# Pair-interaction tower: SBUF halving on GpSimd as a fourth reduction path, row doubling by DMA, four-deep transposed operands, and double-buffered tile outputs

A Trainium2 kernel in raw Bass, reviewed for correctness before it was run.

## The reference

~~~python
import numpy as np
import jax
import jax.numpy as jnp
def _softmax(x, axis=-1):
    return jax.nn.softmax(x, axis=axis)
def _gelu(x):
    return jax.nn.gelu(x, approximate=True)
def _silu(x):
    return jax.nn.silu(x)
def _sigmoid(x):
    return jax.nn.sigmoid(x)
def _layernorm(x, axis=-1, eps=1e-05):
    m = jnp.mean(x, axis=axis, keepdims=True)
    v = jnp.var(x, axis=axis, keepdims=True)
    return (x - m) / jnp.sqrt(v + eps)
def _scatter_add(tgt, idx, src, axis=0):
    return tgt.at[idx].add(src)
def _segment_sum(src, seg, n):
    return jax.ops.segment_sum(src, seg, n)
kernel_name = 'mk_dlrm_tower_d1_rec_r8_258692'
def setup_inputs(seed: int=0):
    np.random.seed(seed)
    _w = jnp.asarray
    def _rec_inputs():
        import jax
        import jax.numpy as jnp
        _tk = jax.random.key(seed)
        dense_ctx = jax.random.normal(jax.random.fold_in(_tk, 190), (512, 16), jnp.float32)
        ids = jnp.stack([jax.random.randint(jax.random.fold_in(_tk, 200 + f), (512,), 0, v, jnp.int32) for f, v in enumerate([1000, 1000, 1250, 1250, 12500, 1250, 12500, 125000, 125000, 1250, 1250, 12500, 12500, 1250, 125000, 12500, 1000, 1000, 1000, 12500, 1000, 1250, 1000, 1250, 12500, 12500, 1000, 1250, 1000, 1000, 1000, 1000])], axis=1)
        tbl_0 = 0.05 * jax.random.normal(jax.random.fold_in(_tk, 500 + 0), (1000, 64), jnp.float32)
        tbl_1 = 0.05 * jax.random.normal(jax.random.fold_in(_tk, 500 + 1), (1000, 64), jnp.float32)
        tbl_2 = 0.05 * jax.random.normal(jax.random.fold_in(_tk, 500 + 2), (1250, 64), jnp.float32)
        tbl_3 = 0.05 * jax.random.normal(jax.random.fold_in(_tk, 500 + 3), (1250, 64), jnp.float32)
        tbl_4 = 0.05 * jax.random.normal(jax.random.fold_in(_tk, 500 + 4), (12500, 64), jnp.float32)
        tbl_5 = 0.05 * jax.random.normal(jax.random.fold_in(_tk, 500 + 5), (1250, 64), jnp.float32)
        tbl_6 = 0.05 * jax.random.normal(jax.random.fold_in(_tk, 500 + 6), (12500, 64), jnp.float32)
        tbl_7 = 0.05 * jax.random.normal(jax.random.fold_in(_tk, 500 + 7), (125000, 64), jnp.float32)
        tbl_8 = 0.05 * jax.random.normal(jax.random.fold_in(_tk, 500 + 8), (125000, 64), jnp.float32)
        tbl_9 = 0.05 * jax.random.normal(jax.random.fold_in(_tk, 500 + 9), (1250, 64), jnp.float32)
        tbl_10 = 0.05 * jax.random.normal(jax.random.fold_in(_tk, 500 + 10), (1250, 64), jnp.float32)
        tbl_11 = 0.05 * jax.random.normal(jax.random.fold_in(_tk, 500 + 11), (12500, 64), jnp.float32)
        tbl_12 = 0.05 * jax.random.normal(jax.random.fold_in(_tk, 500 + 12), (12500, 64), jnp.float32)
        tbl_13 = 0.05 * jax.random.normal(jax.random.fold_in(_tk, 500 + 13), (1250, 64), jnp.float32)
        tbl_14 = 0.05 * jax.random.normal(jax.random.fold_in(_tk, 500 + 14), (125000, 64), jnp.float32)
        tbl_15 = 0.05 * jax.random.normal(jax.random.fold_in(_tk, 500 + 15), (12500, 64), jnp.float32)
        tbl_16 = 0.05 * jax.random.normal(jax.random.fold_in(_tk, 500 + 16), (1000, 64), jnp.float32)
        tbl_17 = 0.05 * jax.random.normal(jax.random.fold_in(_tk, 500 + 17), (1000, 64), jnp.float32)
        tbl_18 = 0.05 * jax.random.normal(jax.random.fold_in(_tk, 500 + 18), (1000, 64), jnp.float32)
        tbl_19 = 0.05 * jax.random.normal(jax.random.fold_in(_tk, 500 + 19), (12500, 64), jnp.float32)
        tbl_20 = 0.05 * jax.random.normal(jax.random.fold_in(_tk, 500 + 20), (1000, 64), jnp.float32)
        tbl_21 = 0.05 * jax.random.normal(jax.random.fold_in(_tk, 500 + 21), (1250, 64), jnp.float32)
        tbl_22 = 0.05 * jax.random.normal(jax.random.fold_in(_tk, 500 + 22), (1000, 64), jnp.float32)
        tbl_23 = 0.05 * jax.random.normal(jax.random.fold_in(_tk, 500 + 23), (1250, 64), jnp.float32)
        tbl_24 = 0.05 * jax.random.normal(jax.random.fold_in(_tk, 500 + 24), (12500, 64), jnp.float32)
        tbl_25 = 0.05 * jax.random.normal(jax.random.fold_in(_tk, 500 + 25), (12500, 64), jnp.float32)
        tbl_26 = 0.05 * jax.random.normal(jax.random.fold_in(_tk, 500 + 26), (1000, 64), jnp.float32)
        tbl_27 = 0.05 * jax.random.normal(jax.random.fold_in(_tk, 500 + 27), (1250, 64), jnp.float32)
        tbl_28 = 0.05 * jax.random.normal(jax.random.fold_in(_tk, 500 + 28), (1000, 64), jnp.float32)
        tbl_29 = 0.05 * jax.random.normal(jax.random.fold_in(_tk, 500 + 29), (1000, 64), jnp.float32)
        tbl_30 = 0.05 * jax.random.normal(jax.random.fold_in(_tk, 500 + 30), (1000, 64), jnp.float32)
        tbl_31 = 0.05 * jax.random.normal(jax.random.fold_in(_tk, 500 + 31), (1000, 64), jnp.float32)
        _rk = jax.random.fold_in(_tk, 7)
        W_top1 = 0.0441942 * jax.random.normal(jax.random.fold_in(_tk, 801), (512, 512), jnp.float32)
        W_top2 = 0.0441942 * jax.random.normal(jax.random.fold_in(_tk, 802), (512, 256), jnp.float32)
        W_top3 = 0.0625 * jax.random.normal(jax.random.fold_in(_tk, 803), (256, 1), jnp.float32)
        b_top1 = jnp.zeros((512,), jnp.float32)
        b_top2 = jnp.zeros((256,), jnp.float32)
        return (dense_ctx, ids, tbl_0, tbl_1, tbl_2, tbl_3, tbl_4, tbl_5, tbl_6, tbl_7, tbl_8, tbl_9, tbl_10, tbl_11, tbl_12, tbl_13, tbl_14, tbl_15, tbl_16, tbl_17, tbl_18, tbl_19, tbl_20, tbl_21, tbl_22, tbl_23, tbl_24, tbl_25, tbl_26, tbl_27, tbl_28, tbl_29, tbl_30, tbl_31, W_top1, b_top1, W_top2, b_top2, W_top3)
    dense_ctx, ids, tbl_0, tbl_1, tbl_2, tbl_3, tbl_4, tbl_5, tbl_6, tbl_7, tbl_8, tbl_9, tbl_10, tbl_11, tbl_12, tbl_13, tbl_14, tbl_15, tbl_16, tbl_17, tbl_18, tbl_19, tbl_20, tbl_21, tbl_22, tbl_23, tbl_24, tbl_25, tbl_26, tbl_27, tbl_28, tbl_29, tbl_30, tbl_31, W_top1, b_top1, W_top2, b_top2, W_top3 = _rec_inputs()
    def _L0_rec_setup():
        import jax, jax.numpy as jnp
        import numpy as np
        B = 256
        NUM_FIELDS = 32
        EMBED = 64
        P = NUM_FIELDS * (NUM_FIELDS - 1) // 2
        _ROW, _COL = np.triu_indices(NUM_FIELDS, k=1)
        ROW_IDX = jnp.asarray(_ROW, dtype=jnp.int32)
        COL_IDX = jnp.asarray(_COL, dtype=jnp.int32)
        key = jax.random.key(seed)
        k1, k2 = jax.random.split(key)
        emb_inputs = jax.random.normal(k1, (B, NUM_FIELDS, EMBED), dtype=jnp.float32)
        fan_in = P * EMBED
        fan_out = EMBED
        std = float(np.sqrt(2.0 / (fan_in + fan_out)))
        kernel = jax.random.normal(k2, (EMBED, P, EMBED), dtype=jnp.float32) * std
        return {'emb_inputs': emb_inputs, 'kernel': kernel}
    _L0_rec_all = _L0_rec_setup()
    _L0_rec_in = {k: v for k, v in _L0_rec_all.items() if k in ('kernel',)}
    del _L0_rec_all
    return {'dense_ctx': dense_ctx, 'ids': ids, 'tbl_0': tbl_0, 'tbl_1': tbl_1, 'tbl_2': tbl_2, 'tbl_3': tbl_3, 'tbl_4': tbl_4, 'tbl_5': tbl_5, 'tbl_6': tbl_6, 'tbl_7': tbl_7, 'tbl_8': tbl_8, 'tbl_9': tbl_9, 'tbl_10': tbl_10, 'tbl_11': tbl_11, 'tbl_12': tbl_12, 'tbl_13': tbl_13, 'tbl_14': tbl_14, 'tbl_15': tbl_15, 'tbl_16': tbl_16, 'tbl_17': tbl_17, 'tbl_18': tbl_18, 'tbl_19': tbl_19, 'tbl_20': tbl_20, 'tbl_21': tbl_21, 'tbl_22': tbl_22, 'tbl_23': tbl_23, 'tbl_24': tbl_24, 'tbl_25': tbl_25, 'tbl_26': tbl_26, 'tbl_27': tbl_27, 'tbl_28': tbl_28, 'tbl_29': tbl_29, 'tbl_30': tbl_30, 'tbl_31': tbl_31, 'W_top1': W_top1, 'b_top1': b_top1, 'W_top2': W_top2, 'b_top2': b_top2, 'W_top3': W_top3, 'L0_rec_kernel': _L0_rec_in['kernel']}
def reference(dense_ctx, ids, tbl_0, tbl_1, tbl_2, tbl_3, tbl_4, tbl_5, tbl_6, tbl_7, tbl_8, tbl_9, tbl_10, tbl_11, tbl_12, tbl_13, tbl_14, tbl_15, tbl_16, tbl_17, tbl_18, tbl_19, tbl_20, tbl_21, tbl_22, tbl_23, tbl_24, tbl_25, tbl_26, tbl_27, tbl_28, tbl_29, tbl_30, tbl_31, W_top1, b_top1, W_top2, b_top2, W_top3, L0_rec_kernel):
    import jax
    import jax.numpy as jnp
    def _L0_rec_ref(emb_inputs, kernel):
        import jax, jax.numpy as jnp
        import numpy as np
        B = 256
        NUM_FIELDS = 32
        EMBED = 64
        P = NUM_FIELDS * (NUM_FIELDS - 1) // 2
        _ROW, _COL = np.triu_indices(NUM_FIELDS, k=1)
        ROW_IDX = jnp.asarray(_ROW, dtype=jnp.int32)
        COL_IDX = jnp.asarray(_COL, dtype=jnp.int32)
        p = emb_inputs[:, ROW_IDX]
        q = emb_inputs[:, COL_IDX]
        return jnp.einsum('bne,hne,bnh->bn', p, kernel, q)
    e = jnp.stack([tbl_0[ids[:, 0]], tbl_1[ids[:, 1]], tbl_2[ids[:, 2]], tbl_3[ids[:, 3]], tbl_4[ids[:, 4]], tbl_5[ids[:, 5]], tbl_6[ids[:, 6]], tbl_7[ids[:, 7]], tbl_8[ids[:, 8]], tbl_9[ids[:, 9]], tbl_10[ids[:, 10]], tbl_11[ids[:, 11]], tbl_12[ids[:, 12]], tbl_13[ids[:, 13]], tbl_14[ids[:, 14]], tbl_15[ids[:, 15]], tbl_16[ids[:, 16]], tbl_17[ids[:, 17]], tbl_18[ids[:, 18]], tbl_19[ids[:, 19]], tbl_20[ids[:, 20]], tbl_21[ids[:, 21]], tbl_22[ids[:, 22]], tbl_23[ids[:, 23]], tbl_24[ids[:, 24]], tbl_25[ids[:, 25]], tbl_26[ids[:, 26]], tbl_27[ids[:, 27]], tbl_28[ids[:, 28]], tbl_29[ids[:, 29]], tbl_30[ids[:, 30]], tbl_31[ids[:, 31]]], axis=1)
    z = _L0_rec_ref(e, L0_rec_kernel)
    z = z.reshape(z.shape[0], -1)
    h = jnp.concatenate([z, dense_ctx], axis=1)
    h = jnp.maximum(h @ W_top1 + b_top1, 0.0)
    h = jnp.maximum(h @ W_top2 + b_top2, 0.0)
    y = h @ W_top3
    return y
_drawn_inputs = setup_inputs
def setup_inputs(seed=0):
    import zlib
    import numpy as np
    out = dict(_drawn_inputs(seed))
    spreads = {'b_top1': (0.0, 0.1), 'b_top2': (0.0, 0.1)}
    factors = {'tbl_0': 8.0,
     'tbl_1': 8.0,
     'tbl_2': 8.0,
     'tbl_3': 8.0,
     'tbl_4': 8.0,
     'tbl_5': 8.0,
     'tbl_6': 8.0,
     'tbl_7': 8.0,
     'tbl_8': 8.0,
     'tbl_9': 8.0,
     'tbl_10': 8.0,
     'tbl_11': 8.0,
     'tbl_12': 8.0,
     'tbl_13': 8.0,
     'tbl_14': 8.0,
     'tbl_15': 8.0,
     'tbl_16': 8.0,
     'tbl_17': 8.0,
     'tbl_18': 8.0,
     'tbl_19': 8.0,
     'tbl_20': 8.0,
     'tbl_21': 8.0,
     'tbl_22': 8.0,
     'tbl_23': 8.0,
     'tbl_24': 8.0,
     'tbl_25': 8.0,
     'tbl_26': 8.0,
     'tbl_27': 8.0,
     'tbl_28': 8.0,
     'tbl_29': 8.0,
     'tbl_30': 8.0,
     'tbl_31': 8.0,
     'L0_rec_kernel': 8.0}
    for name, (base, spread) in spreads.items():
        noise = np.random.default_rng([zlib.crc32(name.encode()), seed]).standard_normal(out[name].shape)
        drawn = base * np.exp(spread * noise) if base else spread * noise
        out[name] = jnp.asarray(drawn.astype(out[name].dtype))
    for name, factor in factors.items():
        out[name] = (out[name] * factor).astype(out[name].dtype)
    return out
~~~

## The kernel before

This version passed the check below.

~~~python
from contextlib import ExitStack
import concourse.bass as bass
from concourse import mybir
FP32 = mybir.dt.float32
FP32R = mybir.dt.float32r
INT32 = mybir.dt.int32
ALU = mybir.AluOpType
ACT = mybir.ActivationFunctionType
AX_X = mybir.AxisListType.X
P = 128
FIELDS = 32
EMB = 64
NPAIR = FIELDS * (FIELDS - 1) // 2
GROUP = 4
NGROUP = FIELDS // GROUP
KCOLS = NPAIR * EMB
KCHUNK = 16
CW = KCOLS // KCHUNK
HW = CW // 2
BANK = 512
PIECE = 2 * BANK
SLOTS = 3
PRODS = 6
RAWS = 3
PART = 8
def pair_column(i, j):
    return j * (j - 1) // 2 + i
def plan_pieces():
    pieces = [[(1, 0, 1), (2, 0, 2), (3, 0, 3)], [(4, 0, 4), (5, 0, 5)], [(6, 0, 6), (7, 0, 7)]]
    for j in range(8, FIELDS):
        pieces.append([(j, 0, min(j, 16))])
        if j > 16:
            pieces.append([(j, 16, j)])
    return pieces
def plan_reductions(pieces, last_tile):
    load = {"V": 0.0, "A": 0.0, "T": 0.0}
    kinds = []
    for k, piece in enumerate(pieces):
        n = sum(i1 - i0 for _, i0, i1 in piece)
        load["V"] += 0.0667 * n + 0.068 * len(piece) + 0.09
        load["T"] += 0.056 * n + 0.12
        load["A"] += 0.12
        cost = {"V": 0.0667 * n + 0.068, "A": 0.24 * n, "T": 0.11 * n}
        can = ["V", "A"] + (["T"] if n >= 12 else [])
        if last_tile and k >= len(pieces) - 3:
            can = ["V"]
        best = min(can, key=lambda e: load[e] + cost[e])
        load[best] += cost[best]
        if best == "T":
            load["V"] += 0.2
        kinds.append(best)
    return kinds
def dlrm_tower(nc, dense, ids, tables, k_raw, w1, b1, w2, b2, w3, ident_in, y_out):
    TILES = ids.shape[1]
    D1 = w1.shape[2]
    D2 = w2.shape[2]
    A1, A2 = w1.shape[1], w2.shape[1]
    M1, M2 = D1 // P, D2 // P
    NDENSE = dense.shape[2]
    pieces = plan_pieces()
    NP = len(pieces)
    kinds = [plan_reductions(pieces, t == TILES - 1) for t in range(TILES)]
    width = [sum(i1 - i0 for _, i0, i1 in piece) for piece in pieces]
    col0 = [pair_column(piece[0][1], piece[0][0]) for piece in pieces]
    group_of = [piece[0][0] // GROUP for piece in pieces]
    first_piece = [group_of.index(g) for g in range(NGROUP)]
    chunk_of = [-(-(col0[k] + width[k]) * EMB // CW) - 1 for k in range(NP)]
    def count(kind, t, k):
        n = sum(kinds[s].count(kind) for s in range(t))
        return n + kinds[t][:k + 1].count(kind)
    with ExitStack() as ctx:
        def sb(name, shape, dt=FP32):
            return ctx.enter_context(nc.sbuf_tensor(name, shape, dt))
        def psum(name, shape):
            return ctx.enter_context(nc.psum_tensor(name, shape, FP32))
        def sem(name):
            return ctx.enter_context(nc.semaphore(name))
        ksplit = sb("ksplit", [P, KCOLS], FP32R)
        early = sb("early", [P, max(RAWS * HW, A1 * D1 + A2 * D2)])
        kraw = early[:, 0:RAWS * HW].rearrange("p (s n) -> p s n", s=RAWS)
        w1_sb = early[:, 0:A1 * D1].rearrange("p (a m) -> p a m", a=A1)
        w2_sb = early[:, A1 * D1:A1 * D1 + A2 * D2].rearrange("p (a m) -> p a m", a=A2)
        ids_sb = sb("ids_sb", [P, TILES, FIELDS], INT32)
        emb = sb("emb", [P, 2, FIELDS, EMB])
        twice = sb("twice", [P, 2, GROUP, 2, EMB])
        qhi = sb("qhi", [P, 2, GROUP * P], FP32R)
        qlo = sb("qlo", [P, 2, GROUP * P], FP32R)
        prod = sb("prod", [P, PRODS, PIECE])
        z = sb("z", [P, TILES, D1])
        ident = sb("ident", [P, P])
        w3_sb = sb("w3_sb", [P, M2])
        b1_sb = sb("b1_sb", [P, M1])
        b2_sb = sb("b2_sb", [P, M2])
        act_t = sb("act_t", [P, D1])
        h1_t = sb("h1_t", [P, D1])
        h2_t = sb("h2_t", [P, D2])
        y_sb = sb("y_sb", [1, TILES * P])
        ps_t = psum("ps_t", [P, SLOTS, PIECE])
        ps_q = psum("ps_q", [P, GROUP * P])
        ps_m = psum("ps_m", [P, BANK])
        ids_in = sem("ids_in")
        ident_sem = sem("ident_sem")
        weights_in = sem("weights_in")
        dense_in = sem("dense_in")
        raw_in = [sem(f"raw_in{s}") for s in range(RAWS)]
        emb_in = [[sem(f"emb_in{b}_{g}") for g in range(NGROUP)] for b in range(2)]
        khi_done = sem("khi_done")
        klo_done = sem("klo_done")
        twice_done = sem("twice_done")
        turned = sem("turned")
        qhi_done = sem("qhi_done")
        qlo_done = sem("qlo_done")
        pairs_done = sem("pairs_done")
        mult_done = sem("mult_done")
        vsum_done = sem("vsum_done")
        asum_done = sem("asum_done")
        tsum_done = sem("tsum_done")
        tfinal_done = sem("tfinal_done")
        tower_mm = sem("tower_mm")
        tower_act = sem("tower_act")
        y_stored = sem("y_stored")
        TOWER = 4
        TOWER_AT = [6, 9, 12, 15]
        T_LAG = 3
        F_LAG = 4
        def side_steps(t, k):
            steps = []
            if t < TILES and k - T_LAG >= 0 and kinds[t][k - T_LAG] == "T":
                steps.append(("T", t, k - T_LAG))
            if t > 0 and k < T_LAG and kinds[t - 1][NP + k - T_LAG] == "T":
                steps.append(("T", t - 1, NP + k - T_LAG))
            if t > 0 and k in TOWER_AT:
                steps.append(("M", t - 1, TOWER_AT.index(k)))
            return steps
        users = [u for t in range(TILES + 1) for k in range(NP if t < TILES else TOWER_AT[-1] + 1)
                 for u in side_steps(t, k)]
        assert len(set(users)) == len(users)
        def wait_ps_m_free(pe, user):
            n = users.index(user)
            if n == 0:
                return
            kind, t, k = users[n - 1]
            if kind == "T":
                pe.wait_ge(tfinal_done, count("T", t, k))
            else:
                pe.wait_ge(tower_act, t * TOWER + k + 1)
        K_AHEAD = 4
        def chunks_at(k):
            if k < 0:
                return range(0, K_AHEAD)
            return range(K_AHEAD + k, K_AHEAD + k + 1) if K_AHEAD + k < KCHUNK else range(0)
        block = ctx.enter_context(nc.Block())
        @block.sync
        def _(sp):
            sp.dma_start(ids_sb[:], ids).then_inc(ids_in, 16)
            for c in range(KCHUNK):
                if c >= RAWS:
                    sp.wait_ge(klo_done, c - RAWS + 1)
                sp.dma_start(kraw[:, c % RAWS, :], k_raw[c]).then_inc(raw_in[c % RAWS], 16)
                if c == 0:
                    sp.dma_start(ident[:], ident_in).then_inc(ident_sem, 16)
            sp.dma_start(z[:, :, NPAIR:NPAIR + NDENSE], dense).then_inc(dense_in, 16)
            sp.wait_ge(klo_done, KCHUNK)
            sp.dma_start(w1_sb, w1).then_inc(weights_in, 16)
            sp.dma_start(w2_sb, w2).then_inc(weights_in, 16)
            sp.dma_start(w3_sb[:], w3).then_inc(weights_in, 16)
            sp.dma_start(b1_sb[:], b1).then_inc(weights_in, 16)
            sp.dma_start(b2_sb[:], b2).then_inc(weights_in, 16)
            sp.wait_ge(tower_act, TILES * TOWER)
            sp.dma_start(y_out, y_sb[:]).then_inc(y_stored, 16)
            sp.wait_ge(y_stored, 16)
        @block.gpsimd
        def _(pool):
            pool.wait_ge(ids_in, 16)
            for t in range(TILES):
                if t >= 2:
                    pool.wait_ge(mult_done, (t - 1) * NP)
                for f in range(FIELDS):
                    pool.indirect_dma_start(
                        emb[:, t % 2, f, :], None, tables[f],
                        bass.IndirectOffsetOnAxis(ap=ids_sb[:, t, f:f + 1], axis=0),
                    ).then_inc(emb_in[t % 2][f // GROUP], 16)
        def wait_emb(eng, t, g):
            eng.wait_ge(emb_in[t % 2][g], 16 * GROUP * (t // 2 + 1))
        @block.scalar
        def _(act):
            def split_chunk(c):
                act.wait_ge(raw_in[c % RAWS], 16 * (c // RAWS + 1))
                for half in range(2):
                    o = c * CW + half * HW
                    rows = slice(half * 64, half * 64 + 64)
                    last = act.activation(ksplit[rows, o:o + HW], kraw[rows, c % RAWS, :], ACT.Copy)
                last.then_inc(khi_done, 1)
            def double_rows(n):
                t, g = divmod(n, NGROUP)
                wait_emb(act, t, g)
                if n >= 2:
                    act.wait_ge(turned, n - 1)
                src = emb[:, t % 2, GROUP * g:GROUP * (g + 1), :]
                act.activation(twice[:, n % 2], src.unsqueeze(2).broadcast_to([P, GROUP, 2, EMB]),
                               ACT.Copy).then_inc(twice_done, 1)
            def high_q(n):
                t, g = divmod(n, NGROUP)
                act.wait_ge(turned, n + 1)
                if n >= 2:
                    s, h = divmod(n - 2, NGROUP)
                    act.wait_ge(pairs_done, s * NP + (first_piece[h + 1] if h + 1 < NGROUP else NP))
                act.activation(qhi[:, n % 2], ps_q[:], ACT.Copy).then_inc(qhi_done, 1)
            def tower(t, step):
                act.wait_ge(tower_mm, t * TOWER + step + 1)
                if step == 0:
                    last = act.activation(act_t[:], ps_m[:], ACT.Copy)
                elif step == 1:
                    act.wait_ge(weights_in, 80)
                    for m in range(M1):
                        last = act.activation(h1_t[:, m * P:(m + 1) * P], ps_m[:, m * P:(m + 1) * P],
                                              ACT.Relu, bias=b1_sb[:, m:m + 1])
                elif step == 2:
                    for m in range(M2):
                        last = act.activation(h2_t[:, m * P:(m + 1) * P], ps_m[:, m * P:(m + 1) * P],
                                              ACT.Relu, bias=b2_sb[:, m:m + 1])
                else:
                    last = act.activation(y_sb[:, t * P:(t + 1) * P], ps_m[0:1, 0:P], ACT.Copy)
                last.then_inc(tower_act, 1)
            def sum_piece(t, k):
                act.wait_ge(mult_done, t * NP + k + 1)
                for c in range(width[k]):
                    src = prod[:, (t * NP + k) % PRODS, c * EMB:(c + 1) * EMB]
                    last = act.activation(src, src, ACT.Copy, accum_out=z[:, t, col0[k] + c:col0[k] + c + 1])
                last.then_inc(asum_done, 1)
            for c in chunks_at(-1):
                split_chunk(c)
            double_rows(0)
            high_q(0)
            for t in range(TILES):
                for k in range(NP):
                    g = group_of[k]
                    n = t * NGROUP + g + 1
                    if t > 0 and k in TOWER_AT:
                        tower(t - 1, TOWER_AT.index(k))
                    if k == first_piece[g] and n < TILES * NGROUP:
                        double_rows(n)
                    if k == first_piece[g] and n < TILES * NGROUP:
                        high_q(n)
                    if t == 0:
                        for c in chunks_at(k):
                            split_chunk(c)
                    if kinds[t][k] == "A":
                        sum_piece(t, k)
            for step in range(TOWER):
                tower(TILES - 1, step)
        @block.vector
        def _(dve):
            def split_chunk(c):
                dve.wait_ge(khi_done, c + 1)
                for half in range(2):
                    o = c * CW + half * HW
                    rows = slice(half * 64, half * 64 + 64)
                    other = slice(64 - half * 64, 128 - half * 64)
                    last = dve.tensor_tensor(ksplit[other, o:o + HW], kraw[rows, c % RAWS, :],
                                             ksplit[rows, o:o + HW], ALU.subtract)
                last.then_inc(klo_done, 1)
            def low_q(n):
                dve.wait_ge(qhi_done, n + 1)
                dve.tensor_tensor(qlo[:, n % 2], ps_q[:], qhi[:, n % 2], ALU.subtract).then_inc(qlo_done, 1)
            def multiply(t, k):
                n = t * NP + k
                if n >= PRODS:
                    s, h = divmod(n - PRODS, NP)
                    done = {"V": vsum_done, "A": asum_done, "T": tsum_done}[kinds[s][h]]
                    dve.wait_ge(done, count(kinds[s][h], s, h))
                dve.wait_ge(pairs_done, n + 1)
                o = 0
                for j, i0, i1 in pieces[k]:
                    w = (i1 - i0) * EMB
                    last = dve.tensor_tensor(
                        prod[:, n % PRODS, o:o + w], ps_t[:, n % SLOTS, o:o + w],
                        emb[:, t % 2, i0:i1, :].rearrange("p i e -> p (i e)"), ALU.mult)
                    o += w
                last.then_inc(mult_done, 1)
            def sum_piece(t, k):
                dve.wait_ge(mult_done, t * NP + k + 1)
                src = prod[:, (t * NP + k) % PRODS, 0:width[k] * EMB].rearrange("p (n e) -> p n e", e=EMB)
                dve.tensor_reduce(z[:, t, col0[k]:col0[k] + width[k]], src, AX_X, ALU.add).then_inc(vsum_done, 1)
            def finish_sum(t, k):
                dve.wait_ge(tsum_done, count("T", t, k))
                src = ps_m[:, 0:width[k] * PART].rearrange("p (n r) -> p n r", r=PART)
                dve.tensor_reduce(z[:, t, col0[k]:col0[k] + width[k]], src, AX_X, ALU.add).then_inc(tfinal_done, 1)
            for c in chunks_at(-1):
                split_chunk(c)
            low_q(0)
            for t in range(TILES):
                for k in range(NP):
                    multiply(t, k)
                    if t == 0:
                        for c in chunks_at(k):
                            split_chunk(c)
                    for lag, kind, do in ((1, "V", sum_piece), (F_LAG, "T", finish_sum)):
                        s, h = divmod(t * NP + k - lag, NP)
                        if s >= 0 and kinds[s][h] == kind:
                            do(s, h)
                    g = group_of[k]
                    n = t * NGROUP + g + 1
                    if k == first_piece[g] and n < TILES * NGROUP:
                        low_q(n)
            t = TILES - 1
            for lag, kind, do in ((F_LAG, "T", finish_sum), (1, "V", sum_piece)):
                for h in range(NP - lag, NP):
                    if kinds[t][h] == kind:
                        do(t, h)
        @block.tensor
        def _(pe):
            def turn(n):
                pe.wait_ge(twice_done, n + 1)
                if n >= 1:
                    pe.wait_ge(qlo_done, n)
                for f in range(GROUP):
                    last = pe.transpose(ps_q[:, f * P:(f + 1) * P],
                                        twice[:, n % 2, f].rearrange("p a e -> p (a e)"), ident[:])
                last.then_inc(turned, 1)
            def bilinear(t, k):
                n = t * NP + k
                if k == first_piece[group_of[k]]:
                    pe.wait_ge(qlo_done, t * NGROUP + group_of[k] + 1)
                if t == 0:
                    pe.wait_ge(klo_done, chunk_of[k] + 1)
                if n >= SLOTS:
                    pe.wait_ge(mult_done, n - SLOTS + 1)
                q = (t * NGROUP + group_of[k]) % 2
                o = 0
                for j, i0, i1 in pieces[k]:
                    f = j % GROUP
                    i = i0
                    while i < i1:
                        w = min((i1 - i) * EMB, BANK - o % BANK)
                        src = pair_column(i, j) * EMB
                        dst = ps_t[:, n % SLOTS, o:o + w]
                        pe.matmul(dst, qhi[:, q, f * P:(f + 1) * P], ksplit[:, src:src + w],
                                  start=True, stop=False)
                        last = pe.matmul(dst, qlo[:, q, f * P:(f + 1) * P], ksplit[:, src:src + w],
                                         start=False, stop=True)
                        o += w
                        i += w // EMB
                last.then_inc(pairs_done, 1)
            def sum_piece(t, k):
                wait_ps_m_free(pe, ("T", t, k))
                pe.wait_ge(mult_done, t * NP + k + 1)
                w = width[k]
                src = prod[:, (t * NP + k) % PRODS, 0:w * EMB].rearrange("p (n s r) -> p s n r", n=w, r=PART)
                dst = ps_m[:, 0:w * PART].rearrange("p (n r) -> p n r", r=PART)
                for s in range(EMB // PART):
                    last = pe.matmul(dst, ident[:], src[:, s], start=(s == 0), stop=(s == EMB // PART - 1))
                last.then_inc(tsum_done, 1)
            def tower(t, step):
                wait_ps_m_free(pe, ("M", t, step))
                if step == 0:
                    pe.wait_ge(vsum_done, count("V", t, NP - 1))
                    pe.wait_ge(asum_done, count("A", t, NP - 1))
                    pe.wait_ge(tfinal_done, count("T", t, NP - 1))
                    pe.wait_ge(dense_in, 16)
                    for a in range(A1):
                        last = pe.transpose(ps_m[:, a * P:(a + 1) * P], z[:, t, a * P:(a + 1) * P], ident[:])
                elif step == 1:
                    pe.wait_ge(weights_in, 80)
                    pe.wait_ge(tower_act, t * TOWER + step)
                    for m in range(M1):
                        for a in range(A1):
                            last = pe.matmul(ps_m[:, m * P:(m + 1) * P], w1_sb[:, a, m * P:(m + 1) * P],
                                             act_t[:, a * P:(a + 1) * P], start=(a == 0), stop=(a == A1 - 1))
                elif step == 2:
                    pe.wait_ge(tower_act, t * TOWER + step)
                    for m in range(M2):
                        for a in range(A2):
                            last = pe.matmul(ps_m[:, m * P:(m + 1) * P], w2_sb[:, a, m * P:(m + 1) * P],
                                             h1_t[:, a * P:(a + 1) * P], start=(a == 0), stop=(a == A2 - 1))
                else:
                    pe.wait_ge(tower_act, t * TOWER + step)
                    for a in range(M2):
                        last = pe.matmul(ps_m[0:1, 0:P], w3_sb[:, a:a + 1], h2_t[:, a * P:(a + 1) * P],
                                         start=(a == 0), stop=(a == M2 - 1))
                last.then_inc(tower_mm, 1)
            def side(t, k):
                for kind, s, what in side_steps(t, k):
                    (sum_piece if kind == "T" else tower)(s, what)
            pe.wait_ge(ident_sem, 16)
            turn(0)
            for t in range(TILES):
                for k in range(NP):
                    bilinear(t, k)
                    g = group_of[k]
                    n = t * NGROUP + g + 1
                    if k == first_piece[g] and n < TILES * NGROUP:
                        turn(n)
                    side(t, k)
            for k in range(TOWER_AT[-1] + 1):
                side(TILES, k)
def kernel(dense_ctx, ids, W_top1, b_top1, W_top2, b_top2, W_top3, L0_rec_kernel, **tbls):
    import numpy as np
    import concourse.bacc as bacc
    from concourse.bass_utils import run_bass_kernel_spmd
    batch = ids.shape[0]
    tiles = batch // P
    row, col = np.triu_indices(FIELDS, k=1)
    order = np.lexsort((row, col))
    k = np.asarray(L0_rec_kernel)[:, order, :].reshape(EMB, KCHUNK, 2, HW)
    w1 = np.asarray(W_top1)
    w1 = np.concatenate([w1[:NPAIR][order], w1[NPAIR:]], axis=0)
    w2 = np.asarray(W_top2)
    def by_partition(a):
        return np.ascontiguousarray(a.reshape(-1, P, a.shape[1]).transpose(1, 0, 2))
    ins = {
        "dense": by_partition(np.asarray(dense_ctx)),
        "ids": by_partition(np.asarray(ids)),
        **{f"tbl_{f}": np.ascontiguousarray(tbls[f"tbl_{f}"]) for f in range(FIELDS)},
        "k_raw": np.ascontiguousarray(k.transpose(1, 2, 0, 3).reshape(KCHUNK, P, HW)),
        "w1": by_partition(w1),
        "b1": np.ascontiguousarray(np.asarray(b_top1).reshape(-1, P).T),
        "w2": by_partition(w2),
        "b2": np.ascontiguousarray(np.asarray(b_top2).reshape(-1, P).T),
        "w3": np.ascontiguousarray(np.asarray(W_top3).reshape(-1, P).T),
        "identity": np.eye(P, dtype=np.float32),
    }
    nc = bacc.Bacc("TRN2", target_bir_lowering=False, num_devices=1)
    ap = {n: nc.dram_tensor(n, a.shape, mybir.dt.from_np(a.dtype), kind="ExternalInput").ap() for n, a in ins.items()}
    y = nc.dram_tensor("y", (1, batch), FP32, kind="ExternalOutput").ap()
    dlrm_tower(nc, ap["dense"], ap["ids"], [ap[f"tbl_{f}"] for f in range(FIELDS)], ap["k_raw"], ap["w1"], ap["b1"],
               ap["w2"], ap["b2"], ap["w3"], ap["identity"], y)
    out = run_bass_kernel_spmd(nc, [ins], core_ids=[0])
    return out.results[0]["y"].reshape(batch, 1)
~~~

## The change

The change takes load off ScalarE and VectorE. Row doubling moves from a ScalarE copy to two SP-queue DMAs, and some 64-wide sums are first halved three times on GpSimd before a short VectorE reduction. The split operands `qhi` and `qlo` get four slots, so that transposes run well ahead of their first use on a fixed schedule, `TURN_AT`. To pay for the space, `z` and `y_sb` keep two tiles instead of four, `h2_t` is folded into `act_t`, and gathers for the next tile are spread through the current one.

~~~diff
--- before.py
+++ after.py
@@ -21,8 +21,9 @@
 PIECE = 2 * BANK
 SLOTS = 3
 PRODS = 6
 RAWS = 3
+QS = 4
 PART = 8
 def pair_column(i, j):
     return j * (j - 1) // 2 + i
 def plan_pieces():
@@ -31,23 +32,26 @@
         pieces.append([(j, 0, min(j, 16))])
         if j > 16:
             pieces.append([(j, 16, j)])
     return pieces
-def plan_reductions(pieces, last_tile):
-    load = {"V": 0.0, "A": 0.0, "T": 0.0}
+def plan_reductions(pieces, tile, tiles, not_t):
+    load = {"V": 0.0, "A": 0.0, "T": 0.0, "G": 0.0}
     kinds = []
     for k, piece in enumerate(pieces):
         n = sum(i1 - i0 for _, i0, i1 in piece)
-        load["V"] += 0.0667 * n + 0.068 * len(piece) + 0.09
-        load["T"] += 0.056 * n + 0.12
-        load["A"] += 0.12
-        cost = {"V": 0.0667 * n + 0.068, "A": 0.24 * n, "T": 0.11 * n}
-        can = ["V", "A"] + (["T"] if n >= 12 else [])
-        if last_tile and k >= len(pieces) - 3:
+        load["V"] += 0.0667 * n + 0.068 * len(piece) + (0.11 if tile else 0.9)
+        load["T"] += 0.060 * n + 0.22
+        load["A"] += 0.2 if tile else 0.9
+        load["G"] += 0.8
+        cost = {"V": 0.0667 * n + 0.068, "A": 0.24 * n, "T": 0.11 * n, "G": 0.122 * n + 0.3}
+        can = ["V", "A"] + (["T", "G"] if n >= 12 else [])
+        if tile and k in not_t:
+            can.remove("T") if "T" in can else None
+        if tile == tiles - 1 and k >= len(pieces) - 3:
             can = ["V"]
         best = min(can, key=lambda e: load[e] + cost[e])
         load[best] += cost[best]
-        if best == "T":
+        if best in "TG":
             load["V"] += 0.2
         kinds.append(best)
     return kinds
 def dlrm_tower(nc, dense, ids, tables, k_raw, w1, b1, w2, b2, w3, ident_in, y_out):
@@ -56,11 +60,17 @@
     D2 = w2.shape[2]
     A1, A2 = w1.shape[1], w2.shape[1]
     M1, M2 = D1 // P, D2 // P
     NDENSE = dense.shape[2]
+    TOWER = 4
+    TOWER_AT = [6, 9, 12, 15]
+    T_LAG = 3
+    G_LAG = 4
+    F_LAG = 4
+    NOT_T = [at - T_LAG for at in TOWER_AT]
     pieces = plan_pieces()
     NP = len(pieces)
-    kinds = [plan_reductions(pieces, t == TILES - 1) for t in range(TILES)]
+    kinds = [plan_reductions(pieces, t, TILES, NOT_T) for t in range(TILES)]
     width = [sum(i1 - i0 for _, i0, i1 in piece) for piece in pieces]
     col0 = [pair_column(piece[0][1], piece[0][0]) for piece in pieces]
     group_of = [piece[0][0] // GROUP for piece in pieces]
     first_piece = [group_of.index(g) for g in range(NGROUP)]
@@ -82,48 +92,45 @@
         w2_sb = early[:, A1 * D1:A1 * D1 + A2 * D2].rearrange("p (a m) -> p a m", a=A2)
         ids_sb = sb("ids_sb", [P, TILES, FIELDS], INT32)
         emb = sb("emb", [P, 2, FIELDS, EMB])
         twice = sb("twice", [P, 2, GROUP, 2, EMB])
-        qhi = sb("qhi", [P, 2, GROUP * P], FP32R)
-        qlo = sb("qlo", [P, 2, GROUP * P], FP32R)
+        qhi = sb("qhi", [P, QS, GROUP * P], FP32R)
+        qlo = sb("qlo", [P, QS, GROUP * P], FP32R)
         prod = sb("prod", [P, PRODS, PIECE])
-        z = sb("z", [P, TILES, D1])
+        z = sb("z", [P, 2, D1])
         ident = sb("ident", [P, P])
         w3_sb = sb("w3_sb", [P, M2])
         b1_sb = sb("b1_sb", [P, M1])
         b2_sb = sb("b2_sb", [P, M2])
         act_t = sb("act_t", [P, D1])
         h1_t = sb("h1_t", [P, D1])
-        h2_t = sb("h2_t", [P, D2])
-        y_sb = sb("y_sb", [1, TILES * P])
+        y_sb = sb("y_sb", [1, 2, P])
         ps_t = psum("ps_t", [P, SLOTS, PIECE])
         ps_q = psum("ps_q", [P, GROUP * P])
         ps_m = psum("ps_m", [P, BANK])
         ids_in = sem("ids_in")
         ident_sem = sem("ident_sem")
         weights_in = sem("weights_in")
-        dense_in = sem("dense_in")
+        dense_in = [sem(f"dense_in{b}") for b in range(2)]
         raw_in = [sem(f"raw_in{s}") for s in range(RAWS)]
         emb_in = [[sem(f"emb_in{b}_{g}") for g in range(NGROUP)] for b in range(2)]
         khi_done = sem("khi_done")
         klo_done = sem("klo_done")
-        twice_done = sem("twice_done")
+        twice_in = [sem(f"twice_in{b}") for b in range(2)]
         turned = sem("turned")
         qhi_done = sem("qhi_done")
         qlo_done = sem("qlo_done")
         pairs_done = sem("pairs_done")
         mult_done = sem("mult_done")
         vsum_done = sem("vsum_done")
         asum_done = sem("asum_done")
         tsum_done = sem("tsum_done")
+        gsum_step = sem("gsum_step")
         tfinal_done = sem("tfinal_done")
+        gfinal_done = sem("gfinal_done")
         tower_mm = sem("tower_mm")
         tower_act = sem("tower_act")
-        y_stored = sem("y_stored")
-        TOWER = 4
-        TOWER_AT = [6, 9, 12, 15]
-        T_LAG = 3
-        F_LAG = 4
+        y_stored = [sem(f"y_stored{b}") for b in range(2)]
         def side_steps(t, k):
             steps = []
             if t < TILES and k - T_LAG >= 0 and kinds[t][k - T_LAG] == "T":
                 steps.append(("T", t, k - T_LAG))
@@ -148,41 +155,99 @@
         def chunks_at(k):
             if k < 0:
                 return range(0, K_AHEAD)
             return range(K_AHEAD + k, K_AHEAD + k + 1) if K_AHEAD + k < KCHUNK else range(0)
+        def wait_emb(eng, t, g):
+            eng.wait_ge(emb_in[t % 2][g], 16 * GROUP * (t // 2 + 1))
+        TURN_AT = [{0: 1, 2: 2, 5: 3, 9: 4, 14: 5, 20: 6, 27: 7} if t == 0 else
+                   {1: 3, 5: 4, 9: 5, 14: 6, 20: 7} for t in range(TILES)]
+        TURN_AT = [{k: t * NGROUP + g for k, g in at.items()} for t, at in enumerate(TURN_AT)]
+        for t, at in enumerate(TURN_AT):
+            if t + 1 < TILES:
+                at.update({k: (t + 1) * NGROUP + g for k, g in {31: 0, 35: 1, 39: 2}.items()})
+        HALVINGS = (EMB // PART).bit_length() - 1
         block = ctx.enter_context(nc.Block())
         @block.sync
         def _(sp):
-            sp.dma_start(ids_sb[:], ids).then_inc(ids_in, 16)
-            for c in range(KCHUNK):
+            def load_chunk(c):
                 if c >= RAWS:
                     sp.wait_ge(klo_done, c - RAWS + 1)
                 sp.dma_start(kraw[:, c % RAWS, :], k_raw[c]).then_inc(raw_in[c % RAWS], 16)
-                if c == 0:
-                    sp.dma_start(ident[:], ident_in).then_inc(ident_sem, 16)
-            sp.dma_start(z[:, :, NPAIR:NPAIR + NDENSE], dense).then_inc(dense_in, 16)
-            sp.wait_ge(klo_done, KCHUNK)
-            sp.dma_start(w1_sb, w1).then_inc(weights_in, 16)
-            sp.dma_start(w2_sb, w2).then_inc(weights_in, 16)
+            def double_rows(n):
+                t, g = divmod(n, NGROUP)
+                wait_emb(sp, t, g)
+                if n >= 2:
+                    sp.wait_ge(turned, n - 1)
+                src = emb[:, t % 2, GROUP * g:GROUP * (g + 1), :]
+                for copy in range(2):
+                    sp.dma_start(twice[:, n % 2, :, copy, :], src).then_inc(twice_in[n % 2], 16)
+            def load_dense(t):
+                if t >= 2:
+                    sp.wait_ge(tower_mm, (t - 2) * TOWER + 1)
+                sp.dma_start(z[:, t % 2, NPAIR:NPAIR + NDENSE], dense[:, t]).then_inc(dense_in[t % 2], 16)
+            def store_y(t):
+                sp.wait_ge(tower_act, (t + 1) * TOWER)
+                sp.dma_start(y_out[:, t * P:(t + 1) * P], y_sb[:, t % 2, :]).then_inc(y_stored[t % 2], 16)
+            sp.dma_start(ids_sb[:], ids).then_inc(ids_in, 16)
+            for c in range(RAWS):
+                load_chunk(c)
+            sp.dma_start(ident[:], ident_in).then_inc(ident_sem, 16)
             sp.dma_start(w3_sb[:], w3).then_inc(weights_in, 16)
             sp.dma_start(b1_sb[:], b1).then_inc(weights_in, 16)
             sp.dma_start(b2_sb[:], b2).then_inc(weights_in, 16)
-            sp.wait_ge(tower_act, TILES * TOWER)
-            sp.dma_start(y_out, y_sb[:]).then_inc(y_stored, 16)
-            sp.wait_ge(y_stored, 16)
+            load_dense(0)
+            load_dense(1)
+            double_rows(0)
+            load_chunk(RAWS)
+            double_rows(1)
+            for t in range(TILES):
+                for k in range(NP):
+                    if t == 0 and RAWS + 1 + k < KCHUNK:
+                        load_chunk(RAWS + 1 + k)
+                    if t == 0 and RAWS + 1 + k == KCHUNK:
+                        sp.wait_ge(klo_done, KCHUNK)
+                        sp.dma_start(w1_sb, w1).then_inc(weights_in, 16)
+                        sp.dma_start(w2_sb, w2).then_inc(weights_in, 16)
+                    n = TURN_AT[t].get(k + 1)
+                    if n is not None and n < TILES * NGROUP:
+                        double_rows(n)
+                    if t > 0 and k == TOWER_AT[-1] + 1:
+                        store_y(t - 1)
+                    if t >= 1 and t + 1 < TILES and k == TOWER_AT[0] + 1:
+                        load_dense(t + 1)
+            store_y(TILES - 1)
+            sp.wait_ge(y_stored[0], 16 * ((TILES + 1) // 2))
+            sp.wait_ge(y_stored[1], 16 * (TILES // 2))
         @block.gpsimd
         def _(pool):
+            steps = [0]
+            def gather(t, f):
+                if t >= 2 and f == 0:
+                    pool.wait_ge(mult_done, (t - 1) * NP)
+                pool.indirect_dma_start(
+                    emb[:, t % 2, f, :], None, tables[f],
+                    bass.IndirectOffsetOnAxis(ap=ids_sb[:, t, f:f + 1], axis=0),
+                ).then_inc(emb_in[t % 2][f // GROUP], 16)
+            def halve(t, k):
+                pool.wait_ge(mult_done, t * NP + k + 1)
+                v = prod[:, (t * NP + k) % PRODS, 0:width[k] * EMB].rearrange("p (n e) -> p n e", e=EMB)
+                w = EMB // 2
+                while w >= PART:
+                    if w < EMB // 2:
+                        pool.wait_ge(gsum_step, steps[0])
+                    pool.tensor_tensor(v[:, :, 0:w], v[:, :, 0:w], v[:, :, w:2 * w], ALU.add).then_inc(gsum_step, 1)
+                    steps[0] += 1
+                    w //= 2
             pool.wait_ge(ids_in, 16)
+            for f in range(FIELDS):
+                gather(0, f)
             for t in range(TILES):
-                if t >= 2:
-                    pool.wait_ge(mult_done, (t - 1) * NP)
-                for f in range(FIELDS):
-                    pool.indirect_dma_start(
-                        emb[:, t % 2, f, :], None, tables[f],
-                        bass.IndirectOffsetOnAxis(ap=ids_sb[:, t, f:f + 1], axis=0),
-                    ).then_inc(emb_in[t % 2][f // GROUP], 16)
-        def wait_emb(eng, t, g):
-            eng.wait_ge(emb_in[t % 2][g], 16 * GROUP * (t // 2 + 1))
+                for k in range(NP):
+                    if kinds[t][k] == "G":
+                        halve(t, k)
+                    if t + 1 < TILES:
+                        for f in range(k * FIELDS // NP, (k + 1) * FIELDS // NP):
+                            gather(t + 1, f)
         @block.scalar
         def _(act):
             def split_chunk(c):
                 act.wait_ge(raw_in[c % RAWS], 16 * (c // RAWS + 1))
@@ -190,23 +255,15 @@
                     o = c * CW + half * HW
                     rows = slice(half * 64, half * 64 + 64)
                     last = act.activation(ksplit[rows, o:o + HW], kraw[rows, c % RAWS, :], ACT.Copy)
                 last.then_inc(khi_done, 1)
-            def double_rows(n):
-                t, g = divmod(n, NGROUP)
-                wait_emb(act, t, g)
-                if n >= 2:
-                    act.wait_ge(turned, n - 1)
-                src = emb[:, t % 2, GROUP * g:GROUP * (g + 1), :]
-                act.activation(twice[:, n % 2], src.unsqueeze(2).broadcast_to([P, GROUP, 2, EMB]),
-                               ACT.Copy).then_inc(twice_done, 1)
             def high_q(n):
                 t, g = divmod(n, NGROUP)
                 act.wait_ge(turned, n + 1)
-                if n >= 2:
-                    s, h = divmod(n - 2, NGROUP)
+                if n >= QS:
+                    s, h = divmod(n - QS, NGROUP)
                     act.wait_ge(pairs_done, s * NP + (first_piece[h + 1] if h + 1 < NGROUP else NP))
-                act.activation(qhi[:, n % 2], ps_q[:], ACT.Copy).then_inc(qhi_done, 1)
+                act.activation(qhi[:, n % QS], ps_q[:], ACT.Copy).then_inc(qhi_done, 1)
             def tower(t, step):
                 act.wait_ge(tower_mm, t * TOWER + step + 1)
                 if step == 0:
                     last = act.activation(act_t[:], ps_m[:], ACT.Copy)
@@ -216,33 +273,31 @@
                         last = act.activation(h1_t[:, m * P:(m + 1) * P], ps_m[:, m * P:(m + 1) * P],
                                               ACT.Relu, bias=b1_sb[:, m:m + 1])
                 elif step == 2:
                     for m in range(M2):
-                        last = act.activation(h2_t[:, m * P:(m + 1) * P], ps_m[:, m * P:(m + 1) * P],
+                        last = act.activation(act_t[:, m * P:(m + 1) * P], ps_m[:, m * P:(m + 1) * P],
                                               ACT.Relu, bias=b2_sb[:, m:m + 1])
                 else:
-                    last = act.activation(y_sb[:, t * P:(t + 1) * P], ps_m[0:1, 0:P], ACT.Copy)
+                    if t >= 2:
+                        act.wait_ge(y_stored[t % 2], 16 * (t // 2))
+                    last = act.activation(y_sb[:, t % 2, :], ps_m[0:1, 0:P], ACT.Copy)
                 last.then_inc(tower_act, 1)
             def sum_piece(t, k):
                 act.wait_ge(mult_done, t * NP + k + 1)
                 for c in range(width[k]):
                     src = prod[:, (t * NP + k) % PRODS, c * EMB:(c + 1) * EMB]
-                    last = act.activation(src, src, ACT.Copy, accum_out=z[:, t, col0[k] + c:col0[k] + c + 1])
+                    last = act.activation(src, src, ACT.Copy, accum_out=z[:, t % 2, col0[k] + c:col0[k] + c + 1])
                 last.then_inc(asum_done, 1)
             for c in chunks_at(-1):
                 split_chunk(c)
-            double_rows(0)
             high_q(0)
+            high_q(1)
             for t in range(TILES):
                 for k in range(NP):
-                    g = group_of[k]
-                    n = t * NGROUP + g + 1
-                    if t > 0 and k in TOWER_AT:
-                        tower(t - 1, TOWER_AT.index(k))
-                    if k == first_piece[g] and n < TILES * NGROUP:
-                        double_rows(n)
-                    if k == first_piece[g] and n < TILES * NGROUP:
-                        high_q(n)
+                    if k + 1 in TURN_AT[t]:
+                        high_q(TURN_AT[t][k + 1])
+                    if t > 0 and k + 1 in TOWER_AT:
+                        tower(t - 1, TOWER_AT.index(k + 1))
                     if t == 0:
                         for c in chunks_at(k):
                             split_chunk(c)
                     if kinds[t][k] == "A":
@@ -261,14 +316,16 @@
                                              ksplit[rows, o:o + HW], ALU.subtract)
                 last.then_inc(klo_done, 1)
             def low_q(n):
                 dve.wait_ge(qhi_done, n + 1)
-                dve.tensor_tensor(qlo[:, n % 2], ps_q[:], qhi[:, n % 2], ALU.subtract).then_inc(qlo_done, 1)
+                dve.tensor_tensor(qlo[:, n % QS], ps_q[:], qhi[:, n % QS], ALU.subtract).then_inc(qlo_done, 1)
             def multiply(t, k):
                 n = t * NP + k
+                if t >= 2 and k == 0:
+                    dve.wait_ge(tower_mm, (t - 2) * TOWER + 1)
                 if n >= PRODS:
                     s, h = divmod(n - PRODS, NP)
-                    done = {"V": vsum_done, "A": asum_done, "T": tsum_done}[kinds[s][h]]
+                    done = {"V": vsum_done, "A": asum_done, "T": tsum_done, "G": gfinal_done}[kinds[s][h]]
                     dve.wait_ge(done, count(kinds[s][h], s, h))
                 dve.wait_ge(pairs_done, n + 1)
                 o = 0
                 for j, i0, i1 in pieces[k]:
@@ -280,13 +337,18 @@
                 last.then_inc(mult_done, 1)
             def sum_piece(t, k):
                 dve.wait_ge(mult_done, t * NP + k + 1)
                 src = prod[:, (t * NP + k) % PRODS, 0:width[k] * EMB].rearrange("p (n e) -> p n e", e=EMB)
-                dve.tensor_reduce(z[:, t, col0[k]:col0[k] + width[k]], src, AX_X, ALU.add).then_inc(vsum_done, 1)
+                dve.tensor_reduce(z[:, t % 2, col0[k]:col0[k] + width[k]], src, AX_X, ALU.add).then_inc(vsum_done, 1)
             def finish_sum(t, k):
                 dve.wait_ge(tsum_done, count("T", t, k))
                 src = ps_m[:, 0:width[k] * PART].rearrange("p (n r) -> p n r", r=PART)
-                dve.tensor_reduce(z[:, t, col0[k]:col0[k] + width[k]], src, AX_X, ALU.add).then_inc(tfinal_done, 1)
+                dve.tensor_reduce(z[:, t % 2, col0[k]:col0[k] + width[k]], src, AX_X, ALU.add).then_inc(tfinal_done, 1)
+            def finish_halved(t, k):
+                dve.wait_ge(gsum_step, HALVINGS * count("G", t, k))
+                src = prod[:, (t * NP + k) % PRODS, 0:width[k] * EMB].rearrange("p (n e) -> p n e", e=EMB)
+                dve.tensor_reduce(z[:, t % 2, col0[k]:col0[k] + width[k]], src[:, :, 0:PART],
+                                  AX_X, ALU.add).then_inc(gfinal_done, 1)
             for c in chunks_at(-1):
                 split_chunk(c)
             low_q(0)
             for t in range(TILES):
@@ -294,25 +356,23 @@
                     multiply(t, k)
                     if t == 0:
                         for c in chunks_at(k):
                             split_chunk(c)
-                    for lag, kind, do in ((1, "V", sum_piece), (F_LAG, "T", finish_sum)):
+                    for lag, kind, do in ((1, "V", sum_piece), (F_LAG, "T", finish_sum), (G_LAG, "G", finish_halved)):
                         s, h = divmod(t * NP + k - lag, NP)
                         if s >= 0 and kinds[s][h] == kind:
                             do(s, h)
-                    g = group_of[k]
-                    n = t * NGROUP + g + 1
-                    if k == first_piece[g] and n < TILES * NGROUP:
-                        low_q(n)
+                    if k in TURN_AT[t]:
+                        low_q(TURN_AT[t][k])
             t = TILES - 1
-            for lag, kind, do in ((F_LAG, "T", finish_sum), (1, "V", sum_piece)):
+            for lag, kind, do in ((G_LAG, "G", finish_halved), (F_LAG, "T", finish_sum), (1, "V", sum_piece)):
                 for h in range(NP - lag, NP):
                     if kinds[t][h] == kind:
                         do(t, h)
         @block.tensor
         def _(pe):
             def turn(n):
-                pe.wait_ge(twice_done, n + 1)
+                pe.wait_ge(twice_in[n % 2], 32 * (n // 2 + 1))
                 if n >= 1:
                     pe.wait_ge(qlo_done, n)
                 for f in range(GROUP):
                     last = pe.transpose(ps_q[:, f * P:(f + 1) * P],
@@ -325,9 +385,9 @@
                 if t == 0:
                     pe.wait_ge(klo_done, chunk_of[k] + 1)
                 if n >= SLOTS:
                     pe.wait_ge(mult_done, n - SLOTS + 1)
-                q = (t * NGROUP + group_of[k]) % 2
+                q = (t * NGROUP + group_of[k]) % QS
                 o = 0
                 for j, i0, i1 in pieces[k]:
                     f = j % GROUP
                     i = i0
@@ -356,11 +416,12 @@
                 if step == 0:
                     pe.wait_ge(vsum_done, count("V", t, NP - 1))
                     pe.wait_ge(asum_done, count("A", t, NP - 1))
                     pe.wait_ge(tfinal_done, count("T", t, NP - 1))
-                    pe.wait_ge(dense_in, 16)
+                    pe.wait_ge(gfinal_done, count("G", t, NP - 1))
+                    pe.wait_ge(dense_in[t % 2], 16 * (t // 2 + 1))
                     for a in range(A1):
-                        last = pe.transpose(ps_m[:, a * P:(a + 1) * P], z[:, t, a * P:(a + 1) * P], ident[:])
+                        last = pe.transpose(ps_m[:, a * P:(a + 1) * P], z[:, t % 2, a * P:(a + 1) * P], ident[:])
                 elif step == 1:
                     pe.wait_ge(weights_in, 80)
                     pe.wait_ge(tower_act, t * TOWER + step)
                     for m in range(M1):
@@ -375,9 +436,9 @@
                                              h1_t[:, a * P:(a + 1) * P], start=(a == 0), stop=(a == A2 - 1))
                 else:
                     pe.wait_ge(tower_act, t * TOWER + step)
                     for a in range(M2):
-                        last = pe.matmul(ps_m[0:1, 0:P], w3_sb[:, a:a + 1], h2_t[:, a * P:(a + 1) * P],
+                        last = pe.matmul(ps_m[0:1, 0:P], w3_sb[:, a:a + 1], act_t[:, a * P:(a + 1) * P],
                                          start=(a == 0), stop=(a == M2 - 1))
                 last.then_inc(tower_mm, 1)
             def side(t, k):
                 for kind, s, what in side_steps(t, k):
@@ -386,12 +447,10 @@
             turn(0)
             for t in range(TILES):
                 for k in range(NP):
                     bilinear(t, k)
-                    g = group_of[k]
-                    n = t * NGROUP + g + 1
-                    if k == first_piece[g] and n < TILES * NGROUP:
-                        turn(n)
+                    if k in TURN_AT[t]:
+                        turn(TURN_AT[t][k])
                     side(t, k)
             for k in range(TOWER_AT[-1] + 1):
                 side(TILES, k)
 def kernel(dense_ctx, ids, W_top1, b_top1, W_top2, b_top2, W_top3, L0_rec_kernel, **tbls):
~~~

## The check

The check is the build for the chip, then a run in the instruction-level simulator with its race detector on. The run must end, and the outputs must be finite and agree with the reference within bounds. The ways it can end:

A. it passes
B. a data race: two accesses to the same memory (SBUF, PSUM or DRAM) that nothing orders, a PSUM bank conflict among them
C. a semaphore race: a wait that different increments can meet, or an increment or clear that is not ordered with a wait and can change what the wait sees
D. deadlock or hang: instructions wait on each other for ever, whether the build finds the cycle, the simulator stops, or the run times out
E. NaN or inf turns up in an output or on the way
F. wrong values: finite, but they differ from the reference by more than the check allows
G. a read of memory that was never written or still holds another tile's data, or an access out of bounds
H. the build refuses the kernel: no space, an operand or instruction that the hardware rules do not allow, or a check of the builder such as low-precision accumulation
I. the chip stops the program with an error

## The review, before the run

Sizes used: TILES=4, NP=42, first_piece = 0, 1, 3, 7, 11, 18, 26, 34.

**Space.** Per partition: `ksplit` 126976, `early` 12288, `ids_sb` 512, `emb` 16384, `twice` 4096, `qhi`+`qlo` 16384, `prod` 24576, `z` 4096, `ident` 512, `act_t`+`h1_t` 4096, `y_sb` 1024, plus small vectors. The total is about 211,000 bytes. The Trainium skill's SBUF page leaves about 208 KiB (212,992), so it fits with under 2 KiB to spare. PSUM stays at 6+1+1 banks.

**Turn schedule.** PE issues turns 0..31 in order. Each lands before its group's first piece: tile 0 turns group 3 at k=5 for piece 7, and later tiles turn group 3 at k=1. SP and ACT use `k + 1`; position 0 is covered by the explicit `double_rows(1)` and `high_q(1)`.

**`qhi`/`qlo`, four slots.** `high_q(n)` waits for the last bilinear of `n - QS`. Turn 11 (tile 1, k=1) needs `pairs_done` ≥ 42, and turn 10 (k=39) needs 34; PE has issued both by then. `qlo` is covered through `qhi_done`. `ps_q` is protected by `pe.wait_ge(qlo_done, n)`.

**`twice`.** Two DMAs give 32 per n on `twice_in[n % 2]`; PE waits for `32 * (n // 2 + 1)`. SP reuses a slot after `turned` ≥ n-1, so increments from different n cannot mix. The two copies interleave in address but share no bytes.

**`emb`.** `gather(t, 0)` waits for `mult_done` ≥ (t-1)*42, so every multiply of tile t-2 is finished. Those multiplies follow the bilinears and turns, and so the doubling DMAs that read the same buffer. The ranges `k * FIELDS // NP` cover f=0..31 exactly.

**G path.** `halve` runs w=32, 16, 8, three steps, matching `HALVINGS`. The Trainium skill's GPSIMD page warns that consecutive Pool instructions are not a barrier; each dependent step here waits on `gsum_step`. VectorE waits for `HALVINGS * count("G", t, k)`. Slot reuse waits on `gfinal_done`, and lag 4 is below PRODS=6.

**`z`, two slots.** `multiply(t, 0)` waits for `tower_mm` ≥ (t-2)*4+1, after the transposes that read the slot. ScalarE's `accum_out` writes follow through `mult_done`. `load_dense` has the same wait, at tile t, k=7, after PE's k=6 tower step. PE also waits for `gfinal_done` and the right `dense_in`.

**`act_t` as h2.** ScalarE writes it after step 2's matmuls, hence after step 1 has read it. Step 3 waits on `tower_act`.

**`y_sb`.** Tiles 2 and 3 wait for `y_stored[t % 2]` ≥ 16. The final waits are 32 and 32, and each semaphore receives two stores.

**SP order, the deadlock risk.** In tile 0, iteration k loads chunk k+4 and needs `klo_done` ≥ k+2. VectorE gives that at iteration k-3 or in its prologue. `double_rows(n)` needs the gathers of its group and turn n-2. ScalarE's `high_q` at k=p-1 waits for PE position p, which needs multiply p-3; VectorE's chunk wait at p-1 therefore resolves. w1 and w2 overwrite `kraw` only after `klo_done` ≥ 16, and `weights_in` totals 80.

**`ps_m`, the least trusted place.** With a T sum at the same PE position, a tower step would wait for VectorE iteration k+1, whose bilinear PE has not issued. `NOT_T` = 3, 6, 9, 12 removes those pieces for t ≥ 1, and tile 0 has no tower step. A T one position earlier finishes at VectorE iteration k, whose bilinear is already issued. For example, piece 8 is summed at 11, finished at 12, and the tower step at 12 proceeds. ScalarE's tower at k-1 needs no later ScalarE work. The last tile allows only V for pieces 39–41, so no T is left over; piece 38 is covered by the drain loops.

**Numerics.** These are the same fp32 sums in another order. Every `z` column is written, including the 16 dense ones.

The remaining doubts are the thin SBUF margin and how finely the detector compares the interleaved `twice` writes.

A 0.85, B 0.04, C 0.02, D 0.04, E 0.005, F 0.01, G 0.005, H 0.025, I 0.005

Forecast: A

## The result

The version passed the check.

## An earlier try

An earlier version of this change deadlocked:

~~~text
DeadlockException: Deadlock detected!
simulate(): machine quiescent with 10 timeline(s) still parked — deadlock:
  core 0 I-1031: parked on SemWait { wait: SyncWait { sync_type: semaphore, id: 139, ant_name: Some("tower_mm"), wait_mode: sem_ge_imm, wait_value: Some(1), wait_reg: None }, receive_overhead_ns: 8 }
  core 0 I-1033: parked on DeviceAcquire { device: Engine { engine: Activation, component: WAIT_STAGE }, role: OTHER, parts: DeviceParts { mask: 65535, mode: 0 } }
  core 0 I-142: parked on SemWait { wait: SyncWait { sync_type: semaphore, id: 139, ant_name: Some("tower_mm"), wait_mode: sem_ge_imm, wait_value: Some(1), wait_reg: None }, receive_overhead_ns: 0 }
  core 0 I-1952: parked on SemWait { wait: SyncWait { sync_type: semaphore, id: 129, ant_name: Some("qhi_done"), wait_mode: sem_ge_imm, wait_value: Some(13), wait_reg: None }, receive_overhead_ns: 7 }
  core 0 I-1954: parked on DeviceAcquire { device: Engine { engine: DVE, component: WAIT_STAGE }, role: OTHER, parts: DeviceParts { mask: 65535, mode: 0 } }
[cut]
~~~

From that version to this one:

~~~diff
--- before.py
+++ after.py
@@ -33,7 +33,7 @@
         if j > 16:
             pieces.append([(j, 16, j)])
     return pieces
-def plan_reductions(pieces, tile, tiles):
+def plan_reductions(pieces, tile, tiles, not_t):
     load = {"V": 0.0, "A": 0.0, "T": 0.0, "G": 0.0}
     kinds = []
     for k, piece in enumerate(pieces):
@@ -44,6 +44,8 @@
         load["G"] += 0.8
         cost = {"V": 0.0667 * n + 0.068, "A": 0.24 * n, "T": 0.11 * n, "G": 0.122 * n + 0.3}
         can = ["V", "A"] + (["T", "G"] if n >= 12 else [])
+        if tile and k in not_t:
+            can.remove("T") if "T" in can else None
         if tile == tiles - 1 and k >= len(pieces) - 3:
             can = ["V"]
         best = min(can, key=lambda e: load[e] + cost[e])
@@ -59,9 +61,15 @@
     A1, A2 = w1.shape[1], w2.shape[1]
     M1, M2 = D1 // P, D2 // P
     NDENSE = dense.shape[2]
+    TOWER = 4
+    TOWER_AT = [6, 9, 12, 15]
+    T_LAG = 3
+    G_LAG = 4
+    F_LAG = 4
+    NOT_T = [at - T_LAG for at in TOWER_AT]
     pieces = plan_pieces()
     NP = len(pieces)
-    kinds = [plan_reductions(pieces, t, TILES) for t in range(TILES)]
+    kinds = [plan_reductions(pieces, t, TILES, NOT_T) for t in range(TILES)]
     width = [sum(i1 - i0 for _, i0, i1 in piece) for piece in pieces]
     col0 = [pair_column(piece[0][1], piece[0][0]) for piece in pieces]
     group_of = [piece[0][0] // GROUP for piece in pieces]
@@ -122,11 +130,6 @@
         tower_mm = sem("tower_mm")
         tower_act = sem("tower_act")
         y_stored = [sem(f"y_stored{b}") for b in range(2)]
-        TOWER = 4
-        TOWER_AT = [6, 9, 12, 15]
-        T_LAG = 3
-        G_LAG = 4
-        F_LAG = 4
         def side_steps(t, k):
             steps = []
             if t < TILES and k - T_LAG >= 0 and kinds[t][k - T_LAG] == "T":
@@ -290,10 +293,10 @@
             high_q(1)
             for t in range(TILES):
                 for k in range(NP):
-                    if t > 0 and k + 2 in TOWER_AT:
-                        tower(t - 1, TOWER_AT.index(k + 2))
                     if k + 1 in TURN_AT[t]:
                         high_q(TURN_AT[t][k + 1])
+                    if t > 0 and k + 1 in TOWER_AT:
+                        tower(t - 1, TOWER_AT.index(k + 1))
                     if t == 0:
                         for c in chunks_at(k):
                             split_chunk(c)
~~~

## Why

The pass rests in part on the order of waits around `ps_m`, and the earlier try shows how narrow that order is.

**The earlier deadlock.** `qhi_done` value 13 is `low_q(12)`, since it waits for `n + 1`. Turn 12 stands at tile 1, k=5 in `TURN_AT` (8 + 4). `tower_mm` value 1 fits ScalarE's `tower(0, 0)` and SP's `load_dense(2)`. The dump is cut before any TensorE wait, so that link comes from the code.

By hand arithmetic, the planner gives piece 2 of tile 1 (13 pairs) to T: T 3.77, V 4.08, G 4.29, A 5.88. In code order:

- ScalarE, k=4: `tower(0, 0)`, then `high_q(12)`. It waited on TensorE's tower step 0.
- TensorE, k=5: `turn(12)` and the T sum of piece 2. At k=6, tower step 0 waits in `wait_ps_m_free` for that piece's `tfinal_done`.
- VectorE, k=5: `low_q(12)`. At k=6: `finish_sum` of piece 2, which supplies `tfinal_done`. `low_q(12)` waits for `high_q(12)`.

So ScalarE waits for TensorE, TensorE for VectorE, and VectorE for a ScalarE instruction behind the parked one.

**What breaks the cycle.** ScalarE now reaches `high_q(TURN_AT[t][k + 1])` before `tower(t - 1, TOWER_AT.index(k + 1))`. `high_q(12)` stays at k=4 and `tower(0, 0)` moves to k=5. `low_q(12)` then completes, VectorE reaches k=6 (whose bilinear TensorE has already issued), and `finish_sum` frees `ps_m`. The diff moves the tower one step later and also swaps the two lines. By trace either alone would break this cycle; neither was run alone.

**`NOT_T`.** Its rule is sound. A T sum at a tower's own position would finish at VectorE's next iteration, whose bilinear stands behind the tower step on TensorE. By hand, though, it changes nothing at these sizes. Pieces 3 and 6 hold 8 and 11 pairs, below the 12 that T needs. Pieces 9 and 12 go to G anyway (11.77 against 12.90 for T, and 16.42 against 16.60). The second margin is thin, so a small change of cost would make the guard matter. A run of this version without it is not shown.

**Other reused storage.**
- `twice`: the two DMAs of each `double_rows(n)` add 32 to `twice_in[n % 2]`, TensorE waits for `32 * (n // 2 + 1)`, and SP refills a slot only after `turned` reaches n-1. Waiting for 16 could accept one copy alone.
- `qhi`/`qlo`: `high_q` waits on `pairs_done` for the last bilinear of turn `n - QS`, and `low_q` follows it through `qhi_done`.
- `prod` on the G path: each later halving waits on `gsum_step`, and VectorE waits for `HALVINGS * count("G", t, k)`. The slot is reused only after `gfinal_done`; lag 4 is below `PRODS` 6.
- `z`: `multiply(t, 0)` and `load_dense(t)` both wait for `(t - 2) * TOWER + 1` on `tower_mm`, after the transposes that read the old slot.
- `emb`: `gather(t, 0)` waits for all multiplies of tile t-2.
- `y_sb`: ScalarE waits on `y_stored[t % 2]` before it writes tiles 2 and 3.

The pass, with the detector on, supports these orders together. It does not show which waits are indispensable, since some orders may also follow from another chain.

## On a chip

The two `twice` copies are written by DMAs in flight together in alternating 256-byte runs; the Trainium skill's page "DMA: Bandwidth & Descriptors" says that transfers below 512 B make the SDMA read, modify and write. It does not say how that acts on neighbouring bytes, so the simulator pass leaves this open for a chip. Nothing shown is a run on a chip.

## The review in hindsight

The forecast was right. The review named `ps_m` as the least trusted place, and the earlier try deadlocked there. The deciding step was the example "piece 8 is summed at 11, finished at 12, and the tower step at 12 proceeds", with the sentence "ScalarE's tower at k-1 needs no later ScalarE work".

That last sentence was stated and not traced, though it is what the earlier try got wrong. Following `finish_sum` of piece 2 at VectorE k=6 back through `low_q` at k=5 to `high_q` on ScalarE would have shown why the order holds.

"`NOT_T` = 3, 6, 9, 12 removes those pieces" gives the guard too much credit. Pieces 3 and 6 are too narrow for T, and by the planner's own sums pieces 9 and 12 go to G.

## What to carry to other kernels

When one PSUM bank serves several users in a fixed order, follow each release through every engine's program order, including unrelated waits that stand before the releasing instruction. The earlier try stalled because ScalarE parked on a tower step ahead of the `high_q` that VectorE needed before it could free the bank. When a wait is moved earlier on an in-order engine, list what that engine still has to issue behind it and who needs that.
